# A change to a kernel

A Trainium2 kernel in Tile for eight cores. Each change is traced through the code before it is run; then its result is given, and at the end why.

## The inputs

From the reference program:

~~~python
kernel_name = 'mk_recurrent_d2_jaxref_r8_0e2e03'
~~~

The reference program's inputs, by name, type and shape, before any split over the cores:

~~~text
L0_attn_x: bfloat16 [32, 256, 128]
L0_attn_Wg_w: bfloat16 [128, 128]
L0_attn_Wg_b: bfloat16 [128]
L0_attn_Wr_w: bfloat16 [128, 128]
L0_attn_Wr_b: bfloat16 [128]
L0_attn_Wk_w: bfloat16 [128, 128]
L0_attn_Wk_b: bfloat16 [128]
L0_attn_Wv_w: bfloat16 [128, 128]
L0_attn_Wv_b: bfloat16 [128]
L0_attn_Wo_w: bfloat16 [128, 128]
L0_attn_Wo_b: bfloat16 [128]
L0_attn_mg: bfloat16 [128]
L0_attn_mr: bfloat16 [128]
L0_attn_mk: bfloat16 [128]
L0_attn_mv: bfloat16 [128]
L0_attn_w: bfloat16 [16, 8]
L0_attn_u: bfloat16 [16, 8]
L0_ffn_W1: bfloat16 [8, 128, 512]
L0_ffn_b1: bfloat16 [8, 512]
L0_ffn_W2: bfloat16 [8, 512, 128]
L0_ffn_b2: bfloat16 [8, 128]
L1_attn_Wqkv: bfloat16 [384, 128]
L1_attn_Wproj: bfloat16 [128, 128]
L1_attn_bproj: bfloat16 [128]
L1_ffn_gate_w: bfloat16 [8, 128]
L1_ffn_gate_b: bfloat16 [8]
L1_ffn_w1: bfloat16 [8, 128, 128]
L1_ffn_b1: bfloat16 [8, 128]
L1_ffn_w2: bfloat16 [8, 128, 128]
L1_ffn_b2: bfloat16 [8, 128]
L1_ffn_w3: bfloat16 [8, 128, 128]
L1_ffn_b3: bfloat16 [8, 128]
~~~

## The kernel

This version passes the check below.

~~~python
import ml_dtypes
import numpy as np
from contextlib import ExitStack
import concourse.bass as bass
from concourse import mybir
A = mybir.AluOpType
F = mybir.ActivationFunctionType
X = mybir.AxisListType.X
BF = mybir.dt.bfloat16
F16 = mybir.dt.float16
F32 = mybir.dt.float32
FR = mybir.dt.float32r
I32 = mybir.dt.int32
E = 8
CHUNKS = [(0, 0, 2, 4), (1, 0, 1, 2), (1, 1, 1, 2)]
ACT_H2 = (1, 5)
DVE_RELU = [{(e, 3) for e in range(E)} | {(e, 1) for e in range(4, E)}] + [{(e, k) for e in range(E) for k in (1, 3)}] * 2
def input_shard_spec():
    return {"L0_attn_x": (("core_a", "core_b", "hbm"), None, None)}
def _consts32():
    ident = np.eye(128, dtype=np.float32)
    blk = np.kron(np.eye(16), np.ones((8, 8))).astype(np.float32) / 8.0
    z = np.zeros((128, 112), np.float32)
    z[np.arange(128), 48 + np.arange(128) // 8] = 1.0 / 8.0
    sel_t = np.zeros((128, 4, 128), np.float32)
    for q in range(4):
        sel_t[16 * q + np.arange(128) // 8, q, np.arange(128)] = 1.0
    iota = np.tile(np.arange(8, dtype=np.float32), (128, 8))
    sel = np.tile((np.eye(8, dtype=np.float32) - 0.5).reshape(1, 64), (128, 1))
    return ident, np.concatenate([ident - blk, z, sel_t.reshape(128, 512), iota, 8 - iota, sel], axis=1)
def _consts16():
    sel = np.repeat(np.eye(8), 128, axis=1)
    return sel.astype(np.float16)
def kernel(tc, ins, outs):
    nc = tc.nc
    v, s, g, t, sy = nc.vector, nc.scalar, nc.gpsimd, nc.tensor, nc.sync
    eye, rest = _consts32()
    c_eye = nc.inline_tensor(eye, name="identity")
    c32 = nc.inline_tensor(rest, name="consts_f32")
    c16 = nc.inline_tensor(_consts16(), name="consts_f16")
    with ExitStack() as ctx:
        sb = ctx.enter_context(tc.sbuf_pool(name="sb", bufs=1))
        ck = ctx.enter_context(tc.sbuf_pool(name="ck", bufs=2))
        wk = ctx.enter_context(tc.sbuf_pool(name="wk", bufs=2))
        hp = ctx.enter_context(tc.sbuf_pool(name="hp", bufs=9))
        dr = ctx.enter_context(tc.tile_pool(name="dr", bufs=2, space=bass.MemoryType.DRAM))
        psh = ctx.enter_context(tc.psum_pool(name="psh", bufs=3))
        psy = ctx.enter_context(tc.psum_pool(name="psy", bufs=1))
        psm = ctx.enter_context(tc.psum_pool(name="psm", bufs=2))
        psa = ctx.enter_context(tc.psum_pool(name="psa", bufs=2))
        def pm(name="m"):
            return psm.tile([128, 512], F32, name=name, tag="m")
        def pa(name="a"):
            return psa.tile([128, 512], F32, name=name, tag="a")
        def ph(name="h"):
            return psh.tile([128, 512], F32, name=name, tag="h")
        def py(name):
            return psy.tile([128, 512], F32, name=name, tag="y")
        dq = [sy, s]
        xall = sb.tile([128, 2, 4, 128], BF, name="xall")
        x2 = ins["L0_attn_x"][:, :, :].rearrange("b n d -> (b n) d")
        sy.dma_start(out=xall[:, 0], in_=x2[0:512, :].rearrange("(p i) d -> p i d", i=4))
        sy.dma_start(out=xall[:, 1].rearrange("p (b i) d -> p b i d", b=2), in_=x2[512:1024, :].rearrange("(b p i) d -> p b i d", b=2, i=2))
        xs_ = [xall[:, 0], xall[:, 1]]
        xch = [xall[:, 0], xall[:, 1, 0:2], xall[:, 1, 2:4]]
        def tok(ap, c):
            if c == 0:
                return ap.rearrange("f (p i) -> f i p", i=4)
            return ap.rearrange("f (b p i) -> f b i p", b=2, i=2)
        def tokt(ap, c, i):
            return tok(ap, c)[:, i, :] if c == 0 else tok(ap, c)[:, i // 2, i % 2, :]
        identf = sb.tile([128, 128], F32, name="identf")
        s.dma_start(out=identf[:], in_=c_eye[:, :])
        identf = identf[:]
        W1 = sb.tile([128, E, 512], FR, name="W1")
        rows = sb.tile([32, 128], BF, name="rows")
        rowsrc = ["L0_attn_mk", "L0_attn_mv", "L0_attn_mr", "L0_attn_mg", "L0_attn_Wk_b", "L0_attn_Wv_b", "L0_attn_Wr_b", "L0_attn_Wg_b", "L0_attn_Wo_b", "L1_attn_bproj"]
        def load_w1(e):
            g.dma_start(out=W1[:, e:e + 2, :], in_=ins["L0_ffn_W1"][e:e + 2, :, :].rearrange("e d f -> d e f"))
        def load_row(n, q):
            q.dma_start(out=rows[n:n + 1, :], in_=ins[rowsrc[n]][:].unsqueeze(0))
        wnat = sb.tile([128, 6, 128], BF, name="wnat")
        wsrc = ["L0_attn_Wk_w", "L0_attn_Wv_w", "L0_attn_Wr_w", "L0_attn_Wg_w", "L0_attn_Wo_w", "L1_attn_Wproj"]
        for n in range(4):
            sy.dma_start(out=wnat[:, n, :], in_=ins[wsrc[n]][:, :])
        for n in range(8):
            load_row(n, g)
        sy.dma_start(out=rows[10:11, :], in_=ins["L0_attn_w"][:, :].rearrange("h d -> (h d)").unsqueeze(0))
        sy.dma_start(out=rows[11:12, :], in_=ins["L0_attn_u"][:, :].rearrange("h d -> (h d)").unsqueeze(0))
        load_w1(0)
        sy.dma_start(out=rows[12:20, :], in_=ins["L1_ffn_b1"][:, :])
        sy.dma_start(out=rows[20:28, :], in_=ins["L1_ffn_b2"][:, :])
        load_row(8, sy)
        load_row(9, sy)
        NR = 28
        b1n = sb.tile([8, 512], BF, name="b1n")
        sy.dma_start(out=b1n[:], in_=ins["L0_ffn_b1"][:, :])
        k16 = sb.tile([8, 8, 128], F16, name="k16")
        sy.dma_start(out=k16[:], in_=c16[:, :].rearrange("e (f p) -> e f p", f=8))
        k32 = sb.tile([128, 944], FR, name="k32")
        s.dma_start(out=k32[:, 752:944].bitcast(F32), in_=c32[:, 752:944])
        s.dma_start(out=k32[:, 0:752].bitcast(F32), in_=c32[:, 0:752])
        center = k32[:, 0:128]
        zsel = k32[:, 128:240]
        selT = k32[0:64, 240:752].rearrange("p (q f) -> p q f", q=4)
        iota8 = k32[:, 752:816].bitcast(F32).rearrange("p (a e) -> p a e", e=8)
        riota = k32[:, 816:848].bitcast(F32).rearrange("p (a e) -> p a e", e=8)
        halfsel = k32[:, 880:944].bitcast(F32).rearrange("p (a e) -> p a e", e=8)
        load_w1(2)
        W2 = sb.tile([128, E, 4, 128], BF, name="W2")
        for e in range(0, E, 4):
            sy.dma_start(out=W2[:, e:e + 4, :, :], in_=ins["L0_ffn_W2"][e:e + 4, :, :].rearrange("e (p c) d -> p e c d", c=4))
        load_w1(4)
        load_w1(6)
        for n in range(4, 6):
            sy.dma_start(out=wnat[:, n, :], in_=ins[wsrc[n]][:, :])
        b2r = sb.tile([8, 128], BF, name="b2r")
        sy.dma_start(out=b2r[:], in_=ins["L0_ffn_b2"][:, :])
        b3r = sb.tile([8, 128], BF, name="b3r")
        sy.dma_start(out=b3r[:], in_=ins["L1_ffn_b3"][:, :])
        gwn = sb.tile([8, 128], BF, name="gwn")
        sy.dma_start(out=gwn[:], in_=ins["L1_ffn_gate_w"][:, :])
        gb = sb.tile([1, 8], FR, name="gb")
        wqkvn = sb.tile([128, 3, 128], BF, name="wqkvn")
        sy.dma_start(out=wqkvn[:], in_=ins["L1_attn_Wqkv"][:, :].rearrange("(a p) m -> p a m", p=128))
        w1r = sb.tile([128, E, 128], FR, name="w1r")
        ew = sb.tile([128, 2, E, 128], BF, name="ew")
        ones32 = sb.tile([1, 128], F32, name="ones32")
        v.memset(ones32[:], 1.0)
        warm = sb.tile([128, 512], BF, name="warm")
        v.memset(warm[:], 0.0)
        for n in range(18):
            p = ph("warm")
            t.matmul(p[:], lhsT=warm[:, 0:128], rhs=warm[:], start=True, stop=True)
        kid = sb.tile([128, 256], BF, name="kid")
        s.activation(out=kid[:, 0:128], in_=identf, func=F.Copy)
        s.activation(out=kid[:, 128:256], in_=identf, func=F.Copy, scale=-1.0)
        ident, nident = kid[:, 0:128], kid[:, 128:256]
        ones1 = sb.tile([1, 128], FR, name="ones1")
        v.tensor_copy(out=ones1[:], in_=ones32[:])
        dec = sb.tile([128, 512], F32, name="dec")
        g.memset(dec[:], 1.0)
        g.memset(dec[:].rearrange("p (b n) -> p b n", b=2)[:, :, 0], 0.0)
        def rsqrt(out, var, n, eps, tag):
            P = var.shape[0]
            ve = wk.tile([P, n], F32, name="ve", tag=tag + "ve")
            v.tensor_scalar(out=ve[:], in0=var, scalar1=float(eps), scalar2=None, op0=A.add)
            sh = wk.tile([P, n], I32, name="sh", tag=tag + "sh")
            v.tensor_scalar(out=sh[:], in0=ve[:].bitcast(I32), scalar1=1, scalar2=None, op0=A.logical_shift_right)
            y = wk.tile([P, n], F32, name="y", tag=tag + "y")
            v.tensor_scalar(out=y[:].bitcast(I32), in0=sh[:], scalar1=-1.0, scalar2=float(0x5F1FFFF9), op0=A.mult, op1=A.add)
            a = wk.tile([P, n], F32, name="a", tag=tag + "a")
            K = 0.703952253
            v.tensor_tensor(out=a[:], in0=y[:], in1=y[:], op=A.mult)
            v.scalar_tensor_tensor(out=a[:], in0=a[:], scalar=-1.0, in1=ve[:], op0=A.mult, op1=A.mult)
            v.scalar_tensor_tensor(out=y[:], in0=a[:], scalar=2.38924456, in1=y[:], op0=A.add, op1=A.mult)
            v.tensor_tensor(out=a[:], in0=y[:], in1=y[:], op=A.mult)
            v.scalar_tensor_tensor(out=a[:], in0=a[:], scalar=-0.5 * K ** 3, in1=ve[:], op0=A.mult, op1=A.mult)
            v.scalar_tensor_tensor(out=out, in0=a[:], scalar=1.5 * K, in1=y[:], op0=A.add, op1=A.mult)
        def stats(xins, tag):
            n = sum(x.shape[1] for x in xins)
            st = wk.tile([128, n, 6], F32, name="st", tag=tag + "st")
            mv = wk.tile([128, n, 2], F32, name="mv", tag=tag + "mv")
            for i in range(n):
                v.bn_stats(st[:, i, :], xins[i // 4][:, i % 4, :])
            for i in range(n):
                v.bn_aggr(mv[:, i, :], st[:, i, :])
            rs = wk.tile([128, n], F32, name="rs", tag=tag + "rs")
            rsqrt(rs[:], mv[:, :, 1], n, 1e-5, tag)
            return mv, rs
        def normalise(xin, dst, mv, rs, tag):
            ni = xin.shape[1]
            nm = wk.tile([128, ni], F32, name="nm", tag=tag + "nm")
            v.scalar_tensor_tensor(out=nm[:], in0=mv[:, :, 0], scalar=-1.0, in1=rs, op0=A.mult, op1=A.mult)
            for i in range(ni):
                if i % 2:
                    s.activation(out=dst[:, i, :], in_=xin[:, i, :], func=F.Identity, scale=rs[:, i:i + 1], bias=nm[:, i:i + 1])
                else:
                    v.tensor_scalar(out=dst[:, i, :], in0=xin[:, i, :], scalar1=mv[:, i, 0:1], scalar2=rs[:, i:i + 1], op0=A.subtract, op1=A.mult)
        mv0, rs0 = stats(xs_, "l0")
        xTs, mTs, mBs = [], [], []
        hv, ha, hr, ht = (wk.tile([128, 8], F32, name=n) for n in ("hv", "ha", "hr", "ht"))
        for c in range(2):
            v.tensor_tensor(out=hv[:, 4 * c:4 * c + 4], in0=xs_[c][:, :, 0], in1=xs_[c][:, :, 1], op=A.add)
        v.scalar_tensor_tensor(out=hv[:], in0=mv0[:, :, 0], scalar=-2.0, in1=hv[:], op0=A.mult, op1=A.add)
        v.tensor_tensor(out=hv[:], in0=hv[:], in1=rs0[:], op=A.mult)
        v.scalar_tensor_tensor(out=ha[:], in0=hv[:], scalar=-1.0, in1=hv[:], op0=A.mult, op1=A.max)
        v.tensor_scalar(out=hr[:], in0=ha[:], scalar1=8388608.0, scalar2=8388608.0, op0=A.add, op1=A.subtract)
        v.tensor_tensor(out=ht[:], in0=hr[:], in1=ha[:], op=A.is_gt)
        v.tensor_tensor(out=hr[:], in0=hr[:], in1=ht[:], op=A.subtract)
        v.tensor_scalar(out=ht[:], in0=hv[:], scalar1=0.0, scalar2=2.0, op0=A.is_ge, op1=A.mult)
        v.scalar_tensor_tensor(out=hr[:], in0=ht[:], scalar=-1.0, in1=hr[:], op0=A.add, op1=A.mult)
        v.tensor_scalar(out=ht[:], in0=hr[:], scalar1=3.5, scalar2=0.125, op0=A.subtract, op1=A.mult)
        v.tensor_scalar(out=ht[:], in0=ht[:], scalar1=12582912.0, scalar2=12582912.0, op0=A.add, op1=A.subtract)
        v.scalar_tensor_tensor(out=hr[:], in0=ht[:], scalar=-8.0, in1=hr[:], op0=A.mult, op1=A.add)
        oh = wk.tile([128, 8, 8], F32, name="oh")
        v.tensor_tensor(out=oh[:], in0=hr[:].unsqueeze(2).broadcast_to([128, 8, 8]), in1=iota8, op=A.is_equal)
        m0 = wk.tile([128, 8, 8], BF, name="m0")
        v.tensor_tensor(out=m0[:, :, 1:8], in0=oh[:, :, 1:8], in1=oh[:, :, 0:7], op=A.add)
        v.tensor_tensor(out=m0[:, :, 0:1], in0=oh[:, :, 0:1], in1=oh[:, :, 7:8], op=A.add)
        for c in range(2):
            xn = ck.tile([128, 4, 128], F32, name="xn")
            normalise(xs_[c], xn, mv0[:, 4 * c:4 * c + 4, :], rs0[:, 4 * c:4 * c + 4], "l0")
            xT = ck.tile([128, 2, 258], FR, name="xT")
            p = pa("xTp")
            for i in range(4):
                t.transpose(tokt(p[:], c, i), xn[:, i, :], identf)
            s.activation(out=xT[:, 0, 1:257], in_=p[:, 0:256], func=F.Copy)
            v.tensor_copy(out=xT[:, 1, 1:257], in_=p[:, 256:512])
            v.tensor_copy(out=xT[:, :, 0:1], in_=xT[:, :, 256:257])
            xTs.append(xT)
        rT = sb.tile([128, 32], F32, name="rT")
        p = psy.tile([128, 1024], BF, name="tr1", tag="y")
        t.transpose(p[:, 0:NR], rows[0:NR, :], ident[0:NR, 0:NR])
        for c in range(4):
            t.transpose(p[:, 32 + 8 * c:40 + 8 * c], b1n[:].rearrange("e (f c) -> e c f", c=4)[:, c, :], ident[0:8, 0:8])
        v.tensor_copy(out=rT[:, 0:NR], in_=p[:, 0:NR])
        b1T = sb.tile([128, 4, 8], F32, name="b1T")
        v.tensor_copy(out=b1T[:], in_=p[:, 32:64].rearrange("p (c e) -> p c e", c=4))
        rb1 = sb.tile([128, 4, 8], F16, name="rb1")
        v.tensor_scalar(out=rb1[:], in0=b1T[:], scalar1=0.0, scalar2=None, op0=A.max)
        bsel = sb.tile([128, 4, E, E], F16, name="bsel")
        for c in range(4):
            v.tensor_tensor(out=bsel[:, c], in0=rb1[:, c, :].unsqueeze(2).broadcast_to([128, E, E]), in1=halfsel, op=A.mult)
        nb2T = sb.tile([128, 8], F32, name="nb2T")
        v.tensor_scalar(out=nb2T[:], in0=rT[:, 20:28], scalar1=-1.0, scalar2=None, op0=A.mult)
        omm = sb.tile([128, 4], F32, name="omm")
        v.tensor_scalar(out=omm[:], in0=rT[:, 0:4], scalar1=-1.0, scalar2=1.0, op0=A.mult, op1=A.add)
        decc = sb.tile([128, 2], F32, name="decc")
        s.activation(out=decc[:, 0:1], in_=rT[:, 10:11], func=F.Exp)
        s.activation(out=decc[:, 1:2], in_=decc[:, 0:1], func=F.Exp, scale=-1.0)
        v.tensor_scalar(out=dec[:], in0=dec[:], scalar1=decc[:, 1:2], scalar2=None, op0=A.mult)
        bsc = sb.tile([128, 3], F32, name="bsc")
        v.tensor_scalar(out=bsc[:, 0:1], in0=rT[:, 7:8], scalar1=0.5, scalar2=None, op0=A.mult)
        v.tensor_scalar(out=bsc[:, 1:2], in0=rT[:, 8:9], scalar1=0.25, scalar2=None, op0=A.mult)
        v.tensor_scalar(out=bsc[:, 2:3], in0=rT[:, 9:10], scalar1=0.5, scalar2=None, op0=A.mult)
        p = psh.tile([128, 1024], BF, name="tr2", tag="h")
        for n in range(4):
            t.transpose(p[:, n * 128:(n + 1) * 128], wnat[:, n, :], ident)
        wmix = sb.tile([128, 4, 2, 128], FR, name="wmix")
        for n in range(4):
            s.activation(out=wmix[:, n, 0, :], in_=p[:, n * 128:(n + 1) * 128], func=F.Copy, scale=rT[:, n:n + 1])
            s.activation(out=wmix[:, n, 1, :], in_=p[:, n * 128:(n + 1) * 128], func=F.Copy, scale=omm[:, n:n + 1])
        woT = sb.tile([128, 128], FR, name="woT")
        wpT = sb.tile([128, 128], BF, name="wpT")
        bsel2 = sb.tile([128, E, E], BF, name="bsel2")
        g.memset(bsel2[:], 0.0)
        for e in range(8):
            if e not in ACT_H2:
                g.tensor_copy(out=bsel2[:, e, e:e + 1], in_=rT[:, 20 + e:21 + e])
        for c in range(2):
            p = pm("mTp")
            for i in range(4):
                t.matmul(tokt(p[0:8, 0:512], c, i), lhsT=m0[:, 4 * c + i, :], rhs=ident, start=True, stop=True)
            mT = ck.tile([8, 512], F16, name="mT")
            v.tensor_copy(out=mT[:], in_=p[0:8, 0:512])
            mB = ck.tile([128, E, 512], F16, name="mB", tag="bB", bufs=3)
            if c == 0:
                for e in range(E):
                    p = ph("mBp")
                    t.matmul(p[:], lhsT=k16[:, e, :], rhs=mT[:], start=True, stop=True)
                    if e % 4 == 3:
                        v.tensor_copy(out=mB[:, e, :], in_=p[:])
                    else:
                        s.activation(out=mB[:, e, :], in_=p[:], func=F.Copy)
            else:
                md = dr.tile([8, 512], F16, name="md")
                sy.dma_start(out=md[:], in_=mT[:])
                for q in range(2):
                    sy.dma_start(out=mB[:, 4 * q:4 * q + 4, :], in_=md[4 * q:4 * q + 4, :].rearrange("e n -> (e n)").unsqueeze(0).broadcast_to([128, 2048]).rearrange("p (e n) -> p e n", e=4))
            mTs.append(mT)
            mBs.append(mB)
        def proj(n, c):
            ps = (pa if n % 2 else pm)("proj")
            t.matmul(ps[:], lhsT=wmix[:, n, 0, :], rhs=xTs[c][:, :, 1:257], start=True, stop=False)
            t.matmul(ps[:], lhsT=wmix[:, n, 1, :], rhs=xTs[c][:, :, 0:256], start=False, stop=True)
            return ps
        def attn0(c):
            kp = proj(0, c)
            kf = wk.tile([128, 512], F32, name="kf", tag="f", bufs=10)
            s.activation(out=kf[:], in_=kp[:], func=F.Identity, bias=rT[:, 4:5])
            vp = proj(1, c)
            kv = wk.tile([128, 512], F32, name="kv", tag="f", bufs=10)
            v.scalar_tensor_tensor(out=kv[:], in0=vp[:], scalar=rT[:, 5:6], in1=kf[:], op0=A.add, op1=A.mult)
            acc = wk.tile([128, 512], F32, name="acc", tag="f", bufs=10)
            v.tensor_tensor_scan(out=acc[:], data0=dec[:], data1=kv[:], initial=0.0, op0=A.mult, op1=A.add)
            v.scalar_tensor_tensor(out=acc[:], in0=kv[:], scalar=rT[:, 11:12], in1=acc[:], op0=A.mult, op1=A.add)
            rp = proj(2, c)
            rw = wk.tile([128, 512], FR, name="rw", tag="f", bufs=10)
            v.scalar_tensor_tensor(out=rw[:], in0=rp[:], scalar=rT[:, 6:7], in1=acc[:], op0=A.add, op1=A.mult)
            gp = proj(3, c)
            tg = wk.tile([128, 512], F32, name="tg", tag="f", bufs=10)
            s.activation(out=tg[:], in_=gp[:], func=F.Tanh, bias=bsc[:, 0:1], scale=0.5)
            cp = pm("cp")
            t.matmul(cp[:], lhsT=center, rhs=rw[:], start=True, stop=True)
            sq = wk.tile([128, 512], FR, name="sq", tag="f", bufs=10)
            s.activation(out=sq[:], in_=cp[:], func=F.Square)
            cent = wk.tile([128, 512], F32, name="cent", tag="f", bufs=10)
            v.scalar_tensor_tensor(out=cent[:], in0=tg[:], scalar=1.0, in1=cp[:], op0=A.add, op1=A.mult)
            vp = pa("varp")
            for q in range(4):
                t.matmul(vp[0:64, 0:128], lhsT=zsel[:, 48 - 16 * q:112 - 16 * q], rhs=sq[:, q * 128:(q + 1) * 128], start=q == 0, stop=q == 3)
            rstd = wk.tile([64, 128], FR, name="rstd")
            rsqrt(rstd[:], vp[0:64, 0:128], 128, 1e-5, "gn")
            rp = pm("rsp")
            for q in range(4):
                t.matmul(rp[:, q * 128:(q + 1) * 128], lhsT=selT[:, q, :], rhs=rstd[:], start=True, stop=True)
            o1 = ck.tile([128, 512], FR, name="o1")
            v.tensor_tensor(out=o1[:], in0=cent[:], in1=rp[:], op=A.mult)
            return o1
        def consts0():
            p = pm("ce0p")
            t.matmul(p[0:8, 0:128], lhsT=ident[0:8, 0:8], rhs=b2r[:], start=True, stop=False)
            for e in range(E):
                for k in range(4):
                    t.matmul(p[0:8, 0:128], lhsT=bsel[:, k, e, :], rhs=W2[:, e, k, :], start=False, stop=(e, k) == (E - 1, 3))
            s.activation(out=ce0[:], in_=p[0:8, 0:128], func=F.Copy)
            p = psa.tile([128, 1024], BF, name="tr4", tag="a")
            for n in range(2):
                t.transpose(p[:, n * 128:(n + 1) * 128], wnat[:, 4 + n, :], ident)
            s.activation(out=woT[:], in_=p[:, 0:128], func=F.Copy, scale=0.125)
            s.activation(out=wpT[:], in_=p[:, 128:256], func=F.Copy, scale=0.5)
        ce0 = sb.tile([8, 128], F16, name="ce0")
        def gated(yp, sp, bias, tscale, base, dst, ni):
            n = ni * 128
            th = wk.tile([128, 512], F32, name="th", tag="f", bufs=10)
            s.activation(out=th[:, 0:n], in_=yp[:, 0:n], func=F.Tanh, scale=tscale)
            u = wk.tile([128, 512], F32, name="u", tag="f", bufs=10)
            v.scalar_tensor_tensor(out=u[:, 0:n], in0=th[:, 0:n], scalar=1.0, in1=yp[:, 0:n], op0=A.add, op1=A.mult)
            G = wk.tile([128, 512], F32, name="G", tag="f", bufs=10)
            v.scalar_tensor_tensor(out=G[:, 0:n], in0=sp[:, 0:n], scalar=bias, in1=u[:, 0:n], op0=A.add, op1=A.mult)
            p = pm("Gp")
            for i in range(ni):
                src = G[:, 0:n].rearrange("f (p i) -> f i p", i=ni)[:, i, :]
                t.transpose(p[:, i * 128:(i + 1) * 128], src, identf)
            v.tensor_tensor(out=dst.rearrange("p i d -> p (i d)"), in0=p[:, 0:n], in1=base.rearrange("p i d -> p (i d)"), op=A.add)
        def moe0(m, o1):
            c, b0, nb, ni = CHUNKS[m]
            n, lo = nb * 256, b0 * 256
            yp = py("y0")
            for e in range(E):
                xm = hp.tile([128, 512], FR, name="xm", bufs=4)
                (v if m == 0 and e in (0, 2) else g).tensor_tensor(out=xm[:, 0:n].rearrange("p (b n) -> p b n", b=nb), in0=xTs[c][:, b0:b0 + nb, 1:257].bitcast(F32), in1=mBs[c][:, e, lo:lo + n].rearrange("p (b n) -> p b n", b=nb), op=A.mult)
                for k in range(4):
                    hps = ph("h0")
                    t.matmul(hps[:, 0:n], lhsT=W1[:, e, :].rearrange("d (f k) -> d k f", k=4)[:, k, :], rhs=xm[:, 0:n], start=True, stop=True)
                    hh = hp.tile([128, 512], F16, name="hh")
                    if (e, k) in DVE_RELU[m]:
                        v.tensor_scalar(out=hh[:, 0:n], in0=hps[:, 0:n], scalar1=b1T[:, k, e:e + 1], scalar2=0.0, op0=A.add, op1=A.max)
                    else:
                        s.activation(out=hh[:, 0:n], in_=hps[:, 0:n], func=F.Relu, bias=b1T[:, k, e:e + 1])
                    t.matmul(yp[:, 0:n], lhsT=W2[:, e, k, :], rhs=hh[:, 0:n], start=(e, k) == (0, 0), stop=False)
                if m == 0 and e == 4:
                    consts0()
            t.matmul(yp[:, 0:n], lhsT=ce0[:], rhs=mTs[c][:, lo:lo + n], start=False, stop=True)
            sp = pm("s0")
            t.matmul(sp[:, 0:n], lhsT=woT[:], rhs=o1[:, lo:lo + n], start=True, stop=True)
            x1 = ck.tile([128, ni, 128], F32, name="x1", tag="x1%d" % ni, bufs=1 if ni == 4 else 2)
            gated(yp, sp, bsc[:, 1:2], 0.25, xch[m], x1[:, 0:ni], ni)
            return x1[:, 0:ni]
        wq = sb.tile([128, 384], FR, name="wq")
        gwT = sb.tile([128, 8], FR, name="gwT")
        ce1 = sb.tile([8, 128], F16, name="ce1")
        for n, nm in enumerate(["L1_ffn_w2", "L1_ffn_w3"]):
            sy.dma_start(out=ew[:, n, :, :], in_=ins[nm][:, :, :].rearrange("e d o -> d e o"))
        def weights1():
            p = psm.tile([128, 1024], BF, name="tr3", tag="m")
            for a in range(3):
                t.transpose(p[:, a * 128:(a + 1) * 128], wqkvn[:, a, :], ident)
            t.transpose(p[:, 384:392], gwn[:], ident[0:8, 0:8])
            pq = p[:, 0:384].rearrange("p (h c) -> p h c", c=24)
            s.activation(out=wq[:, 0:128].rearrange("p (h d) -> p h d", h=16), in_=pq[:, :, 0:8], func=F.Copy)
            s.activation(out=wq[:, 128:256].rearrange("p (h d) -> p h d", h=16), in_=pq[:, :, 8:16], func=F.Copy)
            s.activation(out=wq[:, 256:384].rearrange("p (d h) -> p h d", h=16), in_=pq[:, :, 16:24], func=F.Copy)
            s.activation(out=gwT[:], in_=p[:, 384:392], func=F.Copy)
            p = pm("ce1p")
            t.matmul(p[0:8, 0:128], lhsT=ident[0:8, 0:8], rhs=b3r[:], start=True, stop=False)
            for e in range(E):
                t.matmul(p[0:8, 0:128], lhsT=bsel2[:, e, :], rhs=ew[:, 1, e, :], start=False, stop=e == E - 1)
            s.activation(out=ce1[:], in_=p[0:8, 0:128], func=F.Copy)
        def bc(ap, w=8):
            return ap.unsqueeze(2).broadcast_to([128, ap.shape[1], w])
        def small(name, *shape):
            return wk.tile([128, *shape], F32, name=name, tag="%s%d" % (name, shape[0]))
        def top(src, tag, ni):
            ri = riota[:, 0:ni]
            mx = small(tag + "mx", ni)
            v.tensor_reduce(out=mx[:], in_=src[:], axis=X, op=A.max)
            eq = small(tag + "eq", ni, 8)
            v.tensor_tensor(out=eq[:], in0=src[:], in1=bc(mx[:]), op=A.is_equal)
            v.tensor_tensor(out=eq[:], in0=eq[:], in1=ri, op=A.mult)
            ix = small(tag + "ix", ni)
            v.tensor_reduce(out=ix[:], in_=eq[:], axis=X, op=A.max)
            oh_ = small(tag + "oh", ni, 8)
            v.tensor_tensor(out=oh_[:], in0=ri, in1=bc(ix[:]), op=A.is_equal)
            return mx, oh_
        def norm_gate(m, x1):
            ni = CHUNKS[m][3]
            n = ni * 128
            x1n = ck.tile([128, ni, 128], F32, name="x1n", tag="x1n%d" % ni, bufs=1 if ni == 4 else 2)
            mv, rs = stats([x1], "l1%d" % ni)
            normalise(x1, x1n, mv, rs[:], "l1%d" % ni)
            p = pm("hTp")
            for i in range(ni):
                t.transpose(p[:, 0:n].rearrange("f (p i) -> f i p", i=ni)[:, i, :], x1n[:, i, :], identf)
            hT = ck.tile([128, n], FR, name="hT", tag="hT%d" % ni, bufs=1 if ni == 4 else 2)
            s.activation(out=hT[:, 0:n], in_=p[:, 0:n], func=F.Copy)
            gp = pm("gatep")
            for i in range(ni):
                o = gp[:, i * 8:(i + 1) * 8]
                t.matmul(o, lhsT=tile_of(hT, ni, i), rhs=gwT[:], start=True, stop=False)
                t.matmul(o, lhsT=ones1[:], rhs=gb[:], start=False, stop=True)
            lg = small("lg", ni, 8)
            v.tensor_copy(out=lg[:], in_=gp[:, 0:8 * ni].rearrange("p (a b) -> p a b", b=8))
            mx1, oh1 = top(lg, "t1", ni)
            lg2 = small("lg2", ni, 8)
            v.scalar_tensor_tensor(out=lg2[:], in0=oh1[:], scalar=-1e30, in1=lg[:], op0=A.mult, op1=A.add)
            _, oh2 = top(lg2, "t2", ni)
            ex = small("ex", ni, 8)
            v.tensor_tensor(out=ex[:], in0=lg[:], in1=bc(mx1[:]), op=A.subtract)
            s.activation(out=ex[:], in_=ex[:], func=F.Exp)
            sm = small("sm_", ni)
            v.tensor_reduce(out=sm[:], in_=ex[:], axis=X, op=A.add)
            v.reciprocal(sm[:], sm[:])
            v.tensor_tensor(out=ex[:, :, 0:2], in0=ex[:, :, 0:2], in1=bc(sm[:], 2), op=A.mult)
            cw = small("cw", ni, 8)
            v.tensor_tensor(out=cw[:], in0=oh1[:], in1=ex[:, :, 0:1].broadcast_to([128, ni, 8]), op=A.mult)
            v.tensor_tensor(out=oh2[:], in0=oh2[:], in1=ex[:, :, 1:2].broadcast_to([128, ni, 8]), op=A.mult)
            cwb = wk.tile([128, 4, 8], BF, name="cwb")
            v.tensor_tensor(out=cwb[:, 0:ni], in0=cw[:], in1=oh2[:], op=A.add)
            p = pm("cwTp")
            for i in range(ni):
                t.matmul(p[0:8, 0:n].rearrange("e (p i) -> e i p", i=ni)[:, i, :], lhsT=cwb[:, i, :], rhs=ident, start=True, stop=True)
            cwT = ck.tile([8, n], F16, name="cwT", tag="cwT%d" % ni, bufs=1 if ni == 4 else 2)
            s.activation(out=cwT[:, 0:n], in_=p[0:8, 0:n], func=F.Copy)
            cd = dr.tile([8, 512], F16, name="cd")
            sy.dma_start(out=cd[:, 0:n], in_=cwT[:, 0:n])
            cB = ck.tile([128, E, 512], F16, name="cB", tag="bB", bufs=3)
            for q in range(2):
                sy.dma_start(out=cB[:, 4 * q:4 * q + 4, 0:n], in_=cd[4 * q:4 * q + 4, 0:n].unsqueeze(0).broadcast_to([128, 4, n]))
            return hT, cwT, cB
        def tile_of(a, ni, i):
            return a[:, 0:ni * 128].rearrange("f (p i) -> f i p", i=ni)[:, i, :]
        def attn1(m, hT):
            ni = CHUNKS[m][3]
            attT = ck.tile([128, ni * 128], F16, name="attT", tag="attT%d" % ni, bufs=1 if ni == 4 else 2)
            qs, prs = [None] * 4, [None] * 4
            first = (3, 0, 2, 1) if ni == 4 else (1, 0)
            for i in first:
                bank = pa("qkvp")
                t.matmul(bank[:, 0:384], lhsT=tile_of(hT, ni, i), rhs=wq[:], start=True, stop=True)
                q0 = wk.tile([128, 384], F16, name="qkv", bufs=4)
                s.activation(out=q0[:], in_=bank[:, 0:384], func=F.Copy)
                qs[i] = q0
            def scores(i):
                pr = wk.tile([128, 16, 16, 8], BF, name="pr", tag="prod", bufs=6)
                q3 = qs[i][:, 0:128].rearrange("p (h d) -> p h d", h=16).unsqueeze(2).broadcast_to([128, 16, 16, 8])
                k3 = qs[i][:, 128:256].rearrange("p (h d) -> p h d", h=16).unsqueeze(1).broadcast_to([128, 16, 16, 8])
                (g if i >= 2 else v).tensor_tensor(out=pr[:], in0=q3, in1=k3, op=A.mult)
                prs[i] = pr
            for i in first:
                scores(i)
            for i in (0, 3, 1, 2) if ni == 4 else (0, 1):
                bank = pa("at")
                q0, pr = qs[i], prs[i]
                sc = bank[:, 0:256]
                prr = pr[:].rearrange("p h g d -> p (h g) d")
                for d in range(8):
                    t.matmul(sc, lhsT=ident, rhs=prr[:, :, d], start=d == 0, stop=d == 7)
                mx = wk.tile([128, 16], BF, name="amx")
                sc3 = sc.rearrange("p (h g) -> p h g", g=16)
                v.tensor_reduce(out=mx[:], in_=sc3, axis=X, op=A.max)
                t.matmul(sc3, lhsT=nident, rhs=mx[:].unsqueeze(2).broadcast_to([128, 16, 16]), start=False, stop=True, skip_group_check=True)
                ee = wk.tile([128, 16, 16], F16, name="ee")
                s.activation(out=ee[:], in_=sc3, func=F.Exp, scale=0.125)
                den = bank[:, 384:400]
                for gg in range(16):
                    t.matmul(den, lhsT=ident, rhs=ee[:, :, gg], start=gg == 0, stop=gg == 15)
                rd = wk.tile([128, 16], F32, name="rd")
                v.reciprocal(rd[:], den)
                pv = wk.tile([128, 16, 8, 16], F16, name="pv", tag="prod", bufs=6)
                a3 = ee[:].unsqueeze(2).broadcast_to([128, 16, 8, 16])
                v3 = q0[:, 256:384].rearrange("p (d g) -> p d g", d=8).unsqueeze(1).broadcast_to([128, 16, 8, 16])
                v.tensor_tensor(out=pv[:], in0=a3, in1=v3, op=A.mult)
                pvr = pv[:].rearrange("p h d g -> p (h d) g")
                av = bank[:, 256:384]
                for gg in range(16):
                    t.matmul(av, lhsT=ident, rhs=pvr[:, :, gg], start=gg == 0, stop=gg == 15)
                att = wk.tile([128, 128], BF, name="att")
                v.tensor_tensor(out=att[:].rearrange("p (h d) -> p h d", d=8), in0=av.rearrange("p (h d) -> p h d", d=8), in1=rd[:].unsqueeze(2).broadcast_to([128, 16, 8]), op=A.mult)
                tp = bank[:, 0:128]
                t.matmul(tp, lhsT=att[:], rhs=ident, start=True, stop=True)
                s.activation(out=tile_of(attT, ni, i), in_=tp, func=F.Copy)
            return attT
        def moe1(m, x1, hT, cwT, cB, attT):
            ni = CHUNKS[m][3]
            n = ni * 128
            yp = py("y1")
            for e in range(E):
                hps = ph("h1")
                t.matmul(hps[:, 0:n], lhsT=w1r[:, e, :], rhs=hT[:, 0:n], start=True, stop=True)
                h1 = hp.tile([128, 512], BF, name="h1", tag="hh")
                s.activation(out=h1[:, 0:n], in_=hps[:, 0:n], func=F.Relu, bias=rT[:, 12 + e:13 + e])
                hps = ph("h2")
                t.matmul(hps[:, 0:n], lhsT=ew[:, 0, e, :], rhs=h1[:, 0:n], start=True, stop=True)
                h2 = hp.tile([128, 512], F16, name="h2", tag="hh")
                if e not in ACT_H2:
                    v.scalar_tensor_tensor(out=h2[:, 0:n], in0=hps[:, 0:n], scalar=nb2T[:, e:e + 1], in1=cB[:, e, 0:n], op0=A.max, op1=A.mult)
                else:
                    hr_ = hp.tile([128, 512], F16, name="hr_", tag="hh")
                    s.activation(out=hr_[:, 0:n], in_=hps[:, 0:n], func=F.Relu, bias=rT[:, 20 + e:21 + e])
                    v.tensor_tensor(out=h2[:, 0:n], in0=hr_[:, 0:n], in1=cB[:, e, 0:n], op=A.mult)
                t.matmul(yp[:, 0:n], lhsT=ew[:, 1, e, :], rhs=h2[:, 0:n], start=e == 0, stop=False)
            t.matmul(yp[:, 0:n], lhsT=ce1[:], rhs=cwT[:, 0:n], start=False, stop=True)
            sp = pm("s1")
            t.matmul(sp[:, 0:n], lhsT=wpT[:], rhs=attT[:, 0:n], start=True, stop=True)
            fin = ck.tile([128, ni, 128], BF, name="fin", tag="fin%d" % ni, bufs=1 if ni == 4 else 2)
            gated(yp, sp, bsc[:, 2:3], 0.5, x1, fin[:, 0:ni], ni)
            return fin[:, 0:ni]
        every = sb.tile([128, 8, 1024], BF, name="every")
        M = len(CHUNKS)
        x1, hg, at = [None] * M, [None] * M, [None] * M
        o1 = [attn0(0), attn0(1)]
        x1[0] = moe0(0, o1[0])
        g.dma_start(out=gb[:], in_=ins["L1_ffn_gate_b"][:].unsqueeze(0))
        g.dma_start(out=w1r[:], in_=ins["L1_ffn_w1"][:, :, :].rearrange("e d o -> d e o"))
        weights1()
        hg[0] = norm_gate(0, x1[0])
        at[0] = attn1(0, hg[0][0])
        for m in range(1, M):
            x1[m] = moe0(m, o1[1])
            hg[m] = norm_gate(m, x1[m])
            at[m] = attn1(m, hg[m][0])
        base = [0]
        for ch in CHUNKS:
            base.append(base[-1] + 128 * ch[3])
        with tc.collective(replica_groups=[list(range(8))], shared_outs=[every[:]], sems=M) as cc:
            for m in range(M):
                fin = moe1(m, x1[m], *hg[m], at[m])
                cc.remote_dma_broadcast_einops(every[:, :, base[m]:base[m + 1]], fin.rearrange("p i d -> p (i d)"), remote_sem=cc.sems[m], repeat="R p f -> S p R f")
            for m in range(M):
                lo, hi, ni = base[m], base[m + 1], CHUNKS[m][3]
                cc.wait_inc(cc.sems[m], 16, acquire=[every[:, :, lo:hi]])
                dst = outs[0][:, :, :].rearrange("(r b) n d -> r (b n) d", r=8)[:, lo:hi, :].rearrange("r (p i) d -> p r (i d)", i=ni)
                for q in range(2):
                    dq[q].dma_start(out=dst[:, 4 * q:4 * q + 4], in_=every[:, 4 * q:4 * q + 4, lo:hi])
~~~

## The check

Each version is built for the chip and then run in the instruction-level simulator with its race detector on. The run must end, and the outputs must be finite and agree with the reference within bounds. A version can fail by a data race, a semaphore race, a deadlock, NaN or inf, wrong values, a read of memory that it has not written, or a refusal by the build. The simulator fills memory that was never written with NaN and refuses most reads of bytes that still belong to an earlier tile. Tile gives a tile its slot at its first write; tiles of one tag take their slots in the order in which the code first writes them, while other ready work may be reordered; a deadlock over slots is found when the kernel is built.

## Change 1, to the kernel above

~~~diff
--- before.py
+++ after.py
@@ -12,9 +12,9 @@
 FR = mybir.dt.float32r
 I32 = mybir.dt.int32
 E = 8
-CHUNKS = [(0, 0, 2, 4), (1, 0, 1, 2), (1, 1, 1, 2)]
+CHUNKS = [(0, 0, 2, 4), (1, 0, 2, 4)]
 ACT_H2 = (1, 5)
-DVE_RELU = [{(e, 3) for e in range(E)} | {(e, 1) for e in range(4, E)}] + [{(e, k) for e in range(E) for k in (1, 3)}] * 2
+DVE_RELU = [{(e, 3) for e in range(E)} | {(e, 1) for e in range(4, E)}, {(e, 3) for e in range(E)} | {(e, 1) for e in range(1, E, 2)}]
 def input_shard_spec():
     return {"L0_attn_x": (("core_a", "core_b", "hbm"), None, None)}
 def _consts32():
@@ -59,16 +59,11 @@
         dq = [sy, s]
         xall = sb.tile([128, 2, 4, 128], BF, name="xall")
         x2 = ins["L0_attn_x"][:, :, :].rearrange("b n d -> (b n) d")
-        sy.dma_start(out=xall[:, 0], in_=x2[0:512, :].rearrange("(p i) d -> p i d", i=4))
-        sy.dma_start(out=xall[:, 1].rearrange("p (b i) d -> p b i d", b=2), in_=x2[512:1024, :].rearrange("(b p i) d -> p b i d", b=2, i=2))
+        sy.dma_start(out=xall[:], in_=ins["L0_attn_x"][:, :, :].rearrange("(c b) n d -> c (b n) d", c=2).rearrange("c (p i) d -> p c i d", i=4))
         xs_ = [xall[:, 0], xall[:, 1]]
-        xch = [xall[:, 0], xall[:, 1, 0:2], xall[:, 1, 2:4]]
-        def tok(ap, c):
-            if c == 0:
-                return ap.rearrange("f (p i) -> f i p", i=4)
-            return ap.rearrange("f (b p i) -> f b i p", b=2, i=2)
+        xch = xs_
         def tokt(ap, c, i):
-            return tok(ap, c)[:, i, :] if c == 0 else tok(ap, c)[:, i // 2, i % 2, :]
+            return ap.rearrange("f (p i) -> f i p", i=4)[:, i, :]
         identf = sb.tile([128, 128], F32, name="identf")
         s.dma_start(out=identf[:], in_=c_eye[:, :])
         identf = identf[:]
@@ -179,6 +174,24 @@
                     v.tensor_scalar(out=dst[:, i, :], in0=xin[:, i, :], scalar1=mv[:, i, 0:1], scalar2=rs[:, i:i + 1], op0=A.subtract, op1=A.mult)
         mv0, rs0 = stats(xs_, "l0")
         xTs, mTs, mBs = [], [], []
+        rT = sb.tile([128, 32], F32, name="rT")
+        p = psy.tile([128, 1024], BF, name="tr1", tag="y")
+        t.transpose(p[:, 0:NR], rows[0:NR, :], ident[0:NR, 0:NR])
+        v.tensor_copy(out=rT[:, 0:NR], in_=p[:, 0:NR])
+        omm = sb.tile([128, 4], F32, name="omm")
+        v.tensor_scalar(out=omm[:], in0=rT[:, 0:4], scalar1=-1.0, scalar2=1.0, op0=A.mult, op1=A.add)
+        decc = sb.tile([128, 2], F32, name="decc")
+        s.activation(out=decc[:, 0:1], in_=rT[:, 10:11], func=F.Exp)
+        s.activation(out=decc[:, 1:2], in_=decc[:, 0:1], func=F.Exp, scale=-1.0)
+        p = psh.tile([128, 1024], BF, name="tr2", tag="h")
+        for n in range(4):
+            t.transpose(p[:, n * 128:(n + 1) * 128], wnat[:, n, :], ident)
+        wmix = sb.tile([128, 4, 2, 128], FR, name="wmix")
+        for n in range(4):
+            s.activation(out=wmix[:, n, 0, :], in_=p[:, n * 128:(n + 1) * 128], func=F.Copy, scale=rT[:, n:n + 1])
+            s.activation(out=wmix[:, n, 1, :], in_=p[:, n * 128:(n + 1) * 128], func=F.Copy, scale=omm[:, n:n + 1])
+        woT = sb.tile([128, 128], FR, name="woT")
+        wpT = sb.tile([128, 128], BF, name="wpT")
         hv, ha, hr, ht = (wk.tile([128, 8], F32, name=n) for n in ("hv", "ha", "hr", "ht"))
         for c in range(2):
             v.tensor_tensor(out=hv[:, 4 * c:4 * c + 4], in0=xs_[c][:, :, 0], in1=xs_[c][:, :, 1], op=A.add)
@@ -209,51 +222,15 @@
             v.tensor_copy(out=xT[:, 1, 1:257], in_=p[:, 256:512])
             v.tensor_copy(out=xT[:, :, 0:1], in_=xT[:, :, 256:257])
             xTs.append(xT)
-        rT = sb.tile([128, 32], F32, name="rT")
-        p = psy.tile([128, 1024], BF, name="tr1", tag="y")
-        t.transpose(p[:, 0:NR], rows[0:NR, :], ident[0:NR, 0:NR])
-        for c in range(4):
-            t.transpose(p[:, 32 + 8 * c:40 + 8 * c], b1n[:].rearrange("e (f c) -> e c f", c=4)[:, c, :], ident[0:8, 0:8])
-        v.tensor_copy(out=rT[:, 0:NR], in_=p[:, 0:NR])
-        b1T = sb.tile([128, 4, 8], F32, name="b1T")
-        v.tensor_copy(out=b1T[:], in_=p[:, 32:64].rearrange("p (c e) -> p c e", c=4))
-        rb1 = sb.tile([128, 4, 8], F16, name="rb1")
-        v.tensor_scalar(out=rb1[:], in0=b1T[:], scalar1=0.0, scalar2=None, op0=A.max)
-        bsel = sb.tile([128, 4, E, E], F16, name="bsel")
-        for c in range(4):
-            v.tensor_tensor(out=bsel[:, c], in0=rb1[:, c, :].unsqueeze(2).broadcast_to([128, E, E]), in1=halfsel, op=A.mult)
-        nb2T = sb.tile([128, 8], F32, name="nb2T")
-        v.tensor_scalar(out=nb2T[:], in0=rT[:, 20:28], scalar1=-1.0, scalar2=None, op0=A.mult)
-        omm = sb.tile([128, 4], F32, name="omm")
-        v.tensor_scalar(out=omm[:], in0=rT[:, 0:4], scalar1=-1.0, scalar2=1.0, op0=A.mult, op1=A.add)
-        decc = sb.tile([128, 2], F32, name="decc")
-        s.activation(out=decc[:, 0:1], in_=rT[:, 10:11], func=F.Exp)
-        s.activation(out=decc[:, 1:2], in_=decc[:, 0:1], func=F.Exp, scale=-1.0)
-        v.tensor_scalar(out=dec[:], in0=dec[:], scalar1=decc[:, 1:2], scalar2=None, op0=A.mult)
-        bsc = sb.tile([128, 3], F32, name="bsc")
-        v.tensor_scalar(out=bsc[:, 0:1], in0=rT[:, 7:8], scalar1=0.5, scalar2=None, op0=A.mult)
-        v.tensor_scalar(out=bsc[:, 1:2], in0=rT[:, 8:9], scalar1=0.25, scalar2=None, op0=A.mult)
-        v.tensor_scalar(out=bsc[:, 2:3], in0=rT[:, 9:10], scalar1=0.5, scalar2=None, op0=A.mult)
-        p = psh.tile([128, 1024], BF, name="tr2", tag="h")
-        for n in range(4):
-            t.transpose(p[:, n * 128:(n + 1) * 128], wnat[:, n, :], ident)
-        wmix = sb.tile([128, 4, 2, 128], FR, name="wmix")
-        for n in range(4):
-            s.activation(out=wmix[:, n, 0, :], in_=p[:, n * 128:(n + 1) * 128], func=F.Copy, scale=rT[:, n:n + 1])
-            s.activation(out=wmix[:, n, 1, :], in_=p[:, n * 128:(n + 1) * 128], func=F.Copy, scale=omm[:, n:n + 1])
-        woT = sb.tile([128, 128], FR, name="woT")
-        wpT = sb.tile([128, 128], BF, name="wpT")
-        bsel2 = sb.tile([128, E, E], BF, name="bsel2")
-        g.memset(bsel2[:], 0.0)
-        for e in range(8):
-            if e not in ACT_H2:
-                g.tensor_copy(out=bsel2[:, e, e:e + 1], in_=rT[:, 20 + e:21 + e])
+            for n in range(5 if c == 0 else 0):
+                p = ph("warm2")
+                t.matmul(p[:], lhsT=center, rhs=xT[:, :, 1:257], start=True, stop=True)
         for c in range(2):
             p = pm("mTp")
             for i in range(4):
                 t.matmul(tokt(p[0:8, 0:512], c, i), lhsT=m0[:, 4 * c + i, :], rhs=ident, start=True, stop=True)
             mT = ck.tile([8, 512], F16, name="mT")
-            v.tensor_copy(out=mT[:], in_=p[0:8, 0:512])
+            s.activation(out=mT[:], in_=p[0:8, 0:512], func=F.Copy)
             mB = ck.tile([128, E, 512], F16, name="mB", tag="bB", bufs=3)
             if c == 0:
                 for e in range(E):
@@ -270,6 +247,28 @@
                     sy.dma_start(out=mB[:, 4 * q:4 * q + 4, :], in_=md[4 * q:4 * q + 4, :].rearrange("e n -> (e n)").unsqueeze(0).broadcast_to([128, 2048]).rearrange("p (e n) -> p e n", e=4))
             mTs.append(mT)
             mBs.append(mB)
+        pb = psy.tile([128, 1024], BF, name="tr5", tag="y")
+        for c in range(4):
+            t.transpose(pb[:, 32 + 8 * c:40 + 8 * c], b1n[:].rearrange("e (f c) -> e c f", c=4)[:, c, :], ident[0:8, 0:8])
+        b1T = sb.tile([128, 4, 8], F32, name="b1T")
+        v.tensor_copy(out=b1T[:], in_=pb[:, 32:64].rearrange("p (c e) -> p c e", c=4))
+        rb1 = sb.tile([128, 4, 8], F16, name="rb1")
+        v.tensor_scalar(out=rb1[:], in0=b1T[:], scalar1=0.0, scalar2=None, op0=A.max)
+        bsel = sb.tile([128, 4, E, E], F16, name="bsel")
+        for c in range(4):
+            v.tensor_tensor(out=bsel[:, c], in0=rb1[:, c, :].unsqueeze(2).broadcast_to([128, E, E]), in1=halfsel, op=A.mult)
+        nb2T = sb.tile([128, 8], F32, name="nb2T")
+        v.tensor_scalar(out=nb2T[:], in0=rT[:, 20:28], scalar1=-1.0, scalar2=None, op0=A.mult)
+        v.tensor_scalar(out=dec[:], in0=dec[:], scalar1=decc[:, 1:2], scalar2=None, op0=A.mult)
+        bsc = sb.tile([128, 3], F32, name="bsc")
+        v.tensor_scalar(out=bsc[:, 0:1], in0=rT[:, 7:8], scalar1=0.5, scalar2=None, op0=A.mult)
+        v.tensor_scalar(out=bsc[:, 1:2], in0=rT[:, 8:9], scalar1=0.25, scalar2=None, op0=A.mult)
+        v.tensor_scalar(out=bsc[:, 2:3], in0=rT[:, 9:10], scalar1=0.5, scalar2=None, op0=A.mult)
+        bsel2 = sb.tile([128, E, E], BF, name="bsel2")
+        g.memset(bsel2[:], 0.0)
+        for e in range(8):
+            if e not in ACT_H2:
+                g.tensor_copy(out=bsel2[:, e, e:e + 1], in_=rT[:, 20 + e:21 + e])
         def proj(n, c):
             ps = (pa if n % 2 else pm)("proj")
             t.matmul(ps[:], lhsT=wmix[:, n, 0, :], rhs=xTs[c][:, :, 1:257], start=True, stop=False)
@@ -355,7 +354,7 @@
             t.matmul(yp[:, 0:n], lhsT=ce0[:], rhs=mTs[c][:, lo:lo + n], start=False, stop=True)
             sp = pm("s0")
             t.matmul(sp[:, 0:n], lhsT=woT[:], rhs=o1[:, lo:lo + n], start=True, stop=True)
-            x1 = ck.tile([128, ni, 128], F32, name="x1", tag="x1%d" % ni, bufs=1 if ni == 4 else 2)
+            x1 = ck.tile([128, ni, 128], F32, name="x1", tag="x1%d" % ni, bufs=2)
             gated(yp, sp, bsc[:, 1:2], 0.25, xch[m], x1[:, 0:ni], ni)
             return x1[:, 0:ni]
         wq = sb.tile([128, 384], FR, name="wq")
@@ -397,13 +396,13 @@
         def norm_gate(m, x1):
             ni = CHUNKS[m][3]
             n = ni * 128
-            x1n = ck.tile([128, ni, 128], F32, name="x1n", tag="x1n%d" % ni, bufs=1 if ni == 4 else 2)
+            x1n = ck.tile([128, ni, 128], F32, name="x1n", tag="x1n%d" % ni, bufs=2)
             mv, rs = stats([x1], "l1%d" % ni)
             normalise(x1, x1n, mv, rs[:], "l1%d" % ni)
             p = pm("hTp")
             for i in range(ni):
                 t.transpose(p[:, 0:n].rearrange("f (p i) -> f i p", i=ni)[:, i, :], x1n[:, i, :], identf)
-            hT = ck.tile([128, n], FR, name="hT", tag="hT%d" % ni, bufs=1 if ni == 4 else 2)
+            hT = ck.tile([128, n], FR, name="hT", tag="hT%d" % ni, bufs=2)
             s.activation(out=hT[:, 0:n], in_=p[:, 0:n], func=F.Copy)
             gp = pm("gatep")
             for i in range(ni):
@@ -431,7 +430,7 @@
             p = pm("cwTp")
             for i in range(ni):
                 t.matmul(p[0:8, 0:n].rearrange("e (p i) -> e i p", i=ni)[:, i, :], lhsT=cwb[:, i, :], rhs=ident, start=True, stop=True)
-            cwT = ck.tile([8, n], F16, name="cwT", tag="cwT%d" % ni, bufs=1 if ni == 4 else 2)
+            cwT = ck.tile([8, n], F16, name="cwT", tag="cwT%d" % ni, bufs=2)
             s.activation(out=cwT[:, 0:n], in_=p[0:8, 0:n], func=F.Copy)
             cd = dr.tile([8, 512], F16, name="cd")
             sy.dma_start(out=cd[:, 0:n], in_=cwT[:, 0:n])
@@ -443,7 +442,7 @@
             return a[:, 0:ni * 128].rearrange("f (p i) -> f i p", i=ni)[:, i, :]
         def attn1(m, hT):
             ni = CHUNKS[m][3]
-            attT = ck.tile([128, ni * 128], F16, name="attT", tag="attT%d" % ni, bufs=1 if ni == 4 else 2)
+            attT = ck.tile([128, ni * 128], F16, name="attT", tag="attT%d" % ni, bufs=2)
             qs, prs = [None] * 4, [None] * 4
             first = (3, 0, 2, 1) if ni == 4 else (1, 0)
             for i in first:
@@ -501,7 +500,7 @@
                 t.matmul(hps[:, 0:n], lhsT=w1r[:, e, :], rhs=hT[:, 0:n], start=True, stop=True)
                 h1 = hp.tile([128, 512], BF, name="h1", tag="hh")
                 s.activation(out=h1[:, 0:n], in_=hps[:, 0:n], func=F.Relu, bias=rT[:, 12 + e:13 + e])
-                hps = ph("h2")
+                hps = pa("h2") if m == len(CHUNKS) - 1 else ph("h2")
                 t.matmul(hps[:, 0:n], lhsT=ew[:, 0, e, :], rhs=h1[:, 0:n], start=True, stop=True)
                 h2 = hp.tile([128, 512], F16, name="h2", tag="hh")
                 if e not in ACT_H2:
@@ -514,7 +513,7 @@
             t.matmul(yp[:, 0:n], lhsT=ce1[:], rhs=cwT[:, 0:n], start=False, stop=True)
             sp = pm("s1")
             t.matmul(sp[:, 0:n], lhsT=wpT[:], rhs=attT[:, 0:n], start=True, stop=True)
-            fin = ck.tile([128, ni, 128], BF, name="fin", tag="fin%d" % ni, bufs=1 if ni == 4 else 2)
+            fin = ck.tile([128, ni, 128], BF, name="fin", tag="fin%d" % ni, bufs=2)
             gated(yp, sp, bsc[:, 2:3], 0.5, x1, fin[:, 0:ni], ni)
             return fin[:, 0:ni]
         every = sb.tile([128, 8, 1024], BF, name="every")
~~~

### Trace

1. Inventory, in diff order.
 - `CHUNKS` goes from three entries to two, both `(·, 0, 2, 4)`. `DVE_RELU` gets two sets.
 - `xall` is loaded by one DMA. `xch = xs_`, and `tokt` always uses `i=4`.
 - `rT`, `omm`, `decc`, `tr2`, `wmix`, `woT` and `wpT` move ahead of the hash and normalise code. `tr1` (tag `y`) now holds only columns 0:28.
 - Five `warm2` matmuls (tag `h`) are added after chunk 0's `xT`.
 - `mT` is evacuated by ScalarE. `b1T`, `rb1`, `bsel`, `nb2T`, the `dec` scaling, `bsc` and `bsel2` move after the mask loop, with a new PSUM tile `tr5` (tag `y`).
 - `x1`, `x1n`, `hT`, `cwT`, `attT` and `fin` get `bufs=2`.
 - The last `moe1` takes `h2` from tag `a`.

2. Input load. The source has 1024 tokens of 128. `"(c b) n d -> c (b n) d"` with c=2 gives [2, 512, 128], and the second rearrange gives [128, 2, 4, 128] with steps p 512, c 65536, i 128, d 1. The innermost (i d) is one run of 512 elements, and the destination takes its partitions from dim 0. Partition p, chunk c, index i holds token 512c + 4p + i. For p=127, c=1, i=3 that is 1023, so it stays in bounds.

3. Does every consumer follow the new order for chunk 1? `tokt(p[:], 1, i)` now writes column 4p+i, so PSUM column j is token 512+j. `xT[:, 0, 1:257]` takes columns 0:256 (one batch of 256) and `xT[:, 1, 1:257]` takes the next. The earlier layout (b p i) also gave linear columns. The mask uses `m0[:, 4 * c + i, :]`, whose index 4c+i comes from `hv[:, 4 * c:4 * c + 4]` filled from `xs_[c]`: the same (p, i). `gated` splits G as `"f (p i) -> f i p"` with i=4 and adds `xch[1]` = `xall[:, 1]`, shape [128,4,128]. These agree.

4. Moved parameters: who writes before the first read? `tr1` reads `rows[0:28]`. Rows 0–7 come from `load_row`, 8 and 9 from two later `load_row` calls, 10 and 11 from w and u, 12:20 and 20:28 from b1 and b2, all coded above the new place. `ident` is also above. `rT[:, 0:NR]` is copied before `omm`, `decc` and `wmix`; `wnat` 0..3 are loaded earlier. `woT` and `wpT` get only their tile() call here and are first written in `consts0`, before `s0` and `s1` read them.

5. Second half: `pb` is read as `pb[:, 32:64]`, and four transposes write 32:40, 40:48, 48:56 and 56:64, exactly those columns. The stale rest is unread. `dec` is scaled by `decc[:, 1:2]`, written earlier, and `attn0` comes after in code. `bsc`, `bsel2`, `b1T` and `nb2T` all precede their first readers. `bsel2` columns for experts 1 and 5 keep the memset zero.

6. Can tag `y` with one slot lock up? Its order is `tr1`, `tr5`, `y0`, `y0`, `y1`, `y1`. `tr1`'s only reader is the `rT` copy; `tr5`'s only reader is the `b1T` copy, which needs `b1n` and `ident`. Neither reader needs a later `y` tile. The slot passes along without a cycle.

7. `warm2`: `lhsT=center` is `k32[:, 0:128]`, FR, written by the DMA of columns 0:752. `rhs=xT[:, :, 1:257]` is [128, 2, 256] = 512 columns, all written by the two copies just before, so the unwritten column 257 is not read. Output is 512 fp32, one bank, start and stop both set. `p` is rebound after `xT` has been evacuated. Tag `h` has three slots; five tiles without a reader pass through, each released by its own TensorE write. The Trainium skill's TensorE page has matmuls complete in program order, so overwriting a bank by the next `warm2` matmul, on the same row tile, is ordered. `tr2` before them waits only for the `wmix` activations. If `warm2` cleared written bits, that would be in a bank holding no open accumulation.

8. `mT` through ScalarE: PSUM read, F16 SBUF write, Copy; values 0, 1 or 2. Legal for the engine. The DRAM bounce for chunk 1 still reads `mT` after it.

9. Slots for two large chunks. Tag `bB`, bufs 3: `mB0` slot 0, `mB1` slot 1, `cB0` slot 2, then `cB1` needs one of them. `mB0`'s last reader is `moe0(0)`, coded before, so it frees. `cB0` and `cB1` then live on to `moe1`, and no fifth tile follows. `x14`, `hT4`, `cwT4`, `attT4`: exactly two tiles each, both live until `moe1`; two slots suffice. With one slot the second would have waited on `moe1(0)`, so the bufs edit matters and every one of those tags has it, `fin4` included. `md` and `cd` are DRAM tiles; `cd` is first written twice, once per chunk.

10. `attn1(1)` now has ni=4. `qkv`, bufs 4: q tiles of m=0 are done with at their `pv`, all coded earlier. `prod`, bufs 6: pr3, pr0, pr2, pr1, pv0, pv3 fill six; pv1 takes a slot of pr0 or pr3, whose score matmuls are past; pv2 takes the next. For m=1 the same sequence repeats over freed tiles. Does pr2 hold up an earlier tile? It is used in the last iteration, when pv2 needs only one free slot out of those already released. No cycle.

11. Space. Each changed ck tag was 1 big + 2 half tiles, for example `x1` 2048 + 2×1024 = 4096 bytes; now it is 2×2048 = 4096. The same holds for the others, and all `...2` tags of `small` and `stats` vanish. The total shrinks. PSUM stays 3+1+2+2 = 8 banks.

12. `moe0(1)`: n=512, lo=0, `mBs[1][:, e, 0:512]` viewed as (2, 256) against `xTs[1][:, 0:2, 1:257]`. `DVE_RELU[1]` is indexed by m=1, and both branches compute the same relu with `b1T`. `ce0` is made only for m=0 and persists.

13. `moe1(1)` takes `h2` from tag `a`, two slots. The earlier `a` tiles are the `at` banks of `attn1`, whose last reader is the `attT` copy, needed only by `s1`. Each `h2` is read by one or two engines' single instruction before the slot turns. `pa` is 512 fp32 wide, so n=512 fits one bank. `yp` accumulates in `y`, another bank, so no start flag disturbs it.

14. Collective: M=2, `sems=M`, `base` = [0, 512, 1024]. Broadcasts land in columns 0:512 and 512:1024, disjoint, each with its own semaphore and a wait of 16. The two `fin` tiles sit in separate slots, so no refill meets an outstanding send. The output view `"r (p i) d"` with i=4 matches `every` at token 512m + 4p + i.

15. Weighing. No fault was found. The riskiest accesses are `cB1` on `mB0`'s slot, closed by `moe0(0)` preceding it with every `mB0` reader, and the chunk-1 token order, closed by `tokt`, `xch` and the output view all using i=4. The forecast is a pass; the remaining doubt lies in builder details of the single input DMA.

Verdict before the run: it passes the check (chance of passing: 90 in 100).

### Result

The version passed the check.

## Why change 1 passed

A near version deadlocked:

~~~text
concourse.bass_interp.DeadlockException: Deadlock detected!
Tile x1_1300 (needed by I-1312, InstTensorTensor from kernel.py::335) is waiting for a slot of tag 'x14' of pool 'ck' (bufs=1); all of that tag's slots are held by x1_751.
If the tiles on a line above must be live at the same time, raise bufs= for their tag or give some of them another tag.
Core 0, ins I-1316, InstBNStats from kernel.py::160 deadlocked waiting for instruction I-1312, InstTensorTensor from kernel.py::335 to complete in instruction I-1316
Core 0, ins I-1317, InstBNStats from kernel.py::160 deadlocked waiting for instruction I-1312, InstTensorTensor from kernel.py::335 to complete in instruction I-1317
[cut]
~~~

From that version to this one (the hunks that bear on the fault; 2 others are left out):

~~~diff
--- before.py
+++ after.py
@@ -355,5 +355,5 @@
             sp = pm("s0")
             t.matmul(sp[:, 0:n], lhsT=woT[:], rhs=o1[:, lo:lo + n], start=True, stop=True)
-            x1 = ck.tile([128, ni, 128], F32, name="x1", tag="x1%d" % ni, bufs=1 if ni == 4 else 2)
+            x1 = ck.tile([128, ni, 128], F32, name="x1", tag="x1%d" % ni, bufs=2)
             gated(yp, sp, bsc[:, 1:2], 0.25, xch[m], x1[:, 0:ni], ni)
             return x1[:, 0:ni]
@@ -403,5 +403,5 @@
             for i in range(ni):
                 t.transpose(p[:, 0:n].rearrange("f (p i) -> f i p", i=ni)[:, i, :], x1n[:, i, :], identf)
-            hT = ck.tile([128, n], FR, name="hT", tag="hT%d" % ni, bufs=1 if ni == 4 else 2)
+            hT = ck.tile([128, n], FR, name="hT", tag="hT%d" % ni, bufs=2)
             s.activation(out=hT[:, 0:n], in_=p[:, 0:n], func=F.Copy)
             gp = pm("gatep")
@@ -431,5 +431,5 @@
             for i in range(ni):
                 t.matmul(p[0:8, 0:n].rearrange("e (p i) -> e i p", i=ni)[:, i, :], lhsT=cwb[:, i, :], rhs=ident, start=True, stop=True)
-            cwT = ck.tile([8, n], F16, name="cwT", tag="cwT%d" % ni, bufs=1 if ni == 4 else 2)
+            cwT = ck.tile([8, n], F16, name="cwT", tag="cwT%d" % ni, bufs=2)
             s.activation(out=cwT[:, 0:n], in_=p[0:8, 0:n], func=F.Copy)
             cd = dr.tile([8, 512], F16, name="cd")
@@ -443,5 +443,5 @@
         def attn1(m, hT):
             ni = CHUNKS[m][3]
-            attT = ck.tile([128, ni * 128], F16, name="attT", tag="attT%d" % ni, bufs=1 if ni == 4 else 2)
+            attT = ck.tile([128, ni * 128], F16, name="attT", tag="attT%d" % ni, bufs=2)
             qs, prs = [None] * 4, [None] * 4
             first = (3, 0, 2, 1) if ni == 4 else (1, 0)
~~~

The tightest place is the overlap of the two large chunks. `x1[0]` is written by `moe0(0, o1[0])` and last read as `base` in the `gated` call of `moe1(0)`. In code order that comes after `moe0(1, o1[1])`, `norm_gate(1)` and `attn1(1)`. Both chunks now have ni=4, so both tiles use tag `x14` and must be live together. `bufs=2` on the `x1` line gives each a slot.

The near version had `bufs=1 if ni == 4 else 2`, hence one slot. Its message says x1_1300, needed by I-1312, waits for tag `x14`, held by x1_751; I-1316 and I-1317, the `bn_stats` of the next `norm_gate`, wait on I-1312. The way back is likely tag `m`: `moe1(0)` writes its `s1` and `Gp` tiles only after `hTp` of `norm_gate(1)`, which needs the blocked x1. Deciding rules: the check states that tiles of a tag are first written in code order, and the message shows that a held slot is not reused.

`hT`, `cwT` and `attT` also live until `moe1`, so with one slot each the second tile would have waited on `moe1(0)`. In the old kernel only chunk 0 had ni=4; the two small chunks had two slots of other tags. `bB` holds with three slots, because `mB0` dies with `moe0(0)` before `cB1` is written.

On a chip. No chip run of this version is shown, and a pass in the simulator leaves that open.

The trace in hindsight. The forecast was right. Step 9 decided it: exactly two tiles each of `x14`, `hT4`, `cwT4` and `attT4`, live until `moe1`, and one slot would make the second wait; the near run confirms this for `x14`.

Step 8 is false in "values 0, 1 or 2": `m0` adds two neighbouring columns of a one-hot, so each entry is 0 or 1. Step 13 is false in "one or two engines' single instruction": each `h2` PSUM tile has one reader, the VectorE `scalar_tensor_tensor` or, for experts 1 and 5, the ScalarE Relu.

The pass settles the doubt about the single input DMA for the build and simulator. Step 15 ranks `cB1` and the token order as riskiest, above the `bufs` lines the near run broke on.

To carry over. When chunks are regrouped so that two now share a shape-derived tag, count how many tiles of that tag are live between the first stage and the deferred last stage, and compare with the `bufs` expression written for the old chunk sizes.
